# A change to a kernel

A Trainium2 kernel in Tile for eight cores. Each change is traced through the code before it is run; then its result is given, and at the end why.

## The inputs

From the reference program:

~~~python
kernel_name = 'mk_cond_resid_d1_seqx_r4_1c5ae6'
~~~

The reference program's inputs, by name, type and shape, before any split over the cores:

~~~text
x: bfloat16 [128, 64, 256]
cond_1024: bfloat16 [128, 256]
L0_cond_w_q: bfloat16 [256, 256]
L0_cond_b_q: bfloat16 [256]
L0_cond_w_k: bfloat16 [256, 256]
L0_cond_b_k: bfloat16 [256]
L0_cond_w_v: bfloat16 [256, 256]
L0_cond_b_v: bfloat16 [256]
L0_cond_w_o: bfloat16 [256, 256]
L0_cond_b_o: bfloat16 [256]
L0_cond_w_f1: bfloat16 [256, 1024]
L0_cond_b_f1: bfloat16 [1024]
L0_cond_w_f2: bfloat16 [1024, 256]
L0_cond_b_f2: bfloat16 [256]
L0_cond_w_ada: bfloat16 [256, 1536]
L0_cond_b_ada: bfloat16 [1536]
~~~

## The kernel

This version passes the check below. Parts that the changes do not touch are left out, as marked.

~~~python
import math
import numpy as np
import concourse.bass as bass
from concourse import mybir
from concourse.libnrt import PhysicalAddress, logical_to_physical_core_id
from concourse.masks import make_identity
from concourse.replica_groups import get_dma_mask_from_physical
AF = mybir.ActivationFunctionType
ALU = mybir.AluOpType
AX = mybir.AxisListType
BF = mybir.dt.bfloat16
F32 = mybir.dt.float32
D, H, HD, FF = 256, 16, 16, 1024
NT, NG, GT = 8, 4, 2
EPS = 1e-7
R = math.atanh(float(np.float32(1.0 - 1e-5)))
def _beta(a, b):
    return math.exp(math.lgamma(a) + math.lgamma(b) - math.lgamma(a + b))
BETA = _beta(HD / 2, 0.5) / _beta(D / 2, 0.5)
P0 = "D Ds E F Fs res"
P1 = "D Ds E F Fs res xs hs0 sqv"
P2 = "D Ds E res xs hs0 sqv"
P3 = "xs hs0 sqv"
BIAS = {}
def input_shard_spec():
    ax = ("core_a", "core_b", "hbm")
    return {"x": (ax, None, None), "cond_1024": (ax, None)}
class Lazy:
    def __init__(self, vb, shape_ap, chain):
        self.vb, self.shape_ap, self.chain = vb, shape_ap, chain
    def __getitem__(self, k):
        return Lazy(self.vb, self.shape_ap[k], self.chain + [("__getitem__", (k,), {})])
    def _via(self, m, a, k):
        return Lazy(self.vb, getattr(self.shape_ap, m)(*a, **k), self.chain + [(m, a, k)])
    def rearrange(self, *a, **k):
        return self._via("rearrange", a, k)
    def unsqueeze(self, *a):
        return self._via("unsqueeze", a, {})
    def to_broadcast(self, *a):
        return self._via("to_broadcast", a, {})
    def real(self):
        ap = self.vb.tile
        for m, a, k in self.chain:
            ap = getattr(ap, m)(*a, **k)
        return ap
class VBank:
    def __init__(self, kind, shape, dt, turn):
        self.kind, self.shape, self.dt, self.turn = kind, shape, dt, turn
        self.tile = None
class Op:
    __slots__ = ("eng", "m", "a", "k", "grp", "cost", "deps", "outs", "ndep", "ready", "tail", "vbs", "i", "fin", "hook", "cols", "weight", "key", "stage", "cfg", "tag", "alt")
SWITCH_NS = 109.0
FILL_COLS = 256
class Clock:
    TICK, ENTRY, SLOW, FAST, RATE, CAP = 3413.0, 3060.0, 0.84, 0.515, 1.25, 300.0
    def __init__(self):
        self.count, self.credit, self.at = {}, 0.0, 0.0
    def ns_per_column(self, t):
        return self.FAST if self.count.get(int((t - 1446.0) // self.TICK) - 1, 0.0) >= self.ENTRY else self.SLOW
    def done(self, t, cols):
        k = int((t - 1446.0) // self.TICK)
        self.count[k] = self.count.get(k, 0.0) + cols
        self.credit = min(self.credit - self.RATE * (t - self.at), self.CAP) + cols
        self.at = t
    def wanted(self, t0, t1):
        short = self.RATE * (t1 - self.at) - min(self.credit, self.CAP)
        room = (t1 - t0) * 0.9 / (self.ns_per_column(t0) * FILL_COLS)
        return max(0, int(min(short / FILL_COLS, room)))
class Order:
    LAT = {"PE": 200.0, "DVE": 135.0, "ACT": 150.0, "POOL": 90.0, "SP": 0.0}
    def __init__(self):
        self.ops, self.grp, self.log, self.when, self.stage = [], 0.0, {}, {}, "0"
        self.stream, self.turns, self.taken = "ada", {}, {}
    def turn(self, kind):
        k = (self.stream, kind)
        self.turns[k] = self.turns.get(k, -1) + 1
        return k, self.turns[k]
    @staticmethod
    def region(ap):
        if isinstance(ap, Lazy):
            return id(ap.vb), None
        t = ap.tensor
        key = t.name
        try:
            dims = [list(z) for z in ap.ap]
            p0, pn = ap.start_partition, ap.partition_size
            row = max(int(dims[0][0]), 1)
            f0 = int(ap.offset) % row
            f1 = f0 + sum(int(st) * (int(c) - 1) for st, c in dims[1:]) + 1
            return key, (p0, p0 + pn, f0, f1)
        except Exception:
            return key, (0, 128, 0, 1 << 30)
    def operands(self, m, a, k):
        def is_ap(v):
            return isinstance(v, Lazy) or (hasattr(v, "tensor") and hasattr(v, "ap"))
        outs, ins_ = [], []
        a = list(a)
        for n, v in k.items():
            if is_ap(v):
                (outs if n in ("out", "accum_out") else ins_).append(v)
        if "out" not in k:
            outs.append(a[0])
            a = a[1:]
        ins_ += [v for v in a if is_ap(v)]
        return outs, ins_
    @staticmethod
    def cost(eng, m, outs, ins_, k):
        def n(ap):
            ap = ap.shape_ap if isinstance(ap, Lazy) else ap
            r = 1
            for z in ap.shape[1:]:
                r *= int(z)
            return r
        def psum(ap):
            return isinstance(ap, Lazy)
        def bf(ap):
            return (ap.vb.dt if isinstance(ap, Lazy) else ap.dtype) == BF
        o = outs[-1] if outs else None
        full = max([n(z) for z in outs] + [n(z) for z in ins_])
        if eng == "PE":
            return max(14.0, n(outs[0]) * 0.52)
        if eng == "SP":
            return 50.0
        anyp = any(psum(z) for z in outs + ins_)
        allbf = all(bf(z) for z in outs + ins_ if n(z) > 1)
        if eng == "ACT":
            aps = sum(1 for z in (k.get("scale"), k.get("bias")) if z is not None and not isinstance(z, float))
            return 93 * aps + (max(95.0, 50 + 0.835 * full) if anyp else max(95.0, 90 + 0.85 * full)) + (93 if "accum_out" in k else 0)
        if eng == "POOL":
            return 60 + 0.9 * full if m == "memset" else 146 + (1.88 if m == "tensor_tensor" else 4.0) * full
        if m == "reciprocal":
            return 66 + 6.3 * full
        aps = sum(1 for z in ins_ if n(z) == 1)
        if m == "tensor_scalar" and allbf and not anyp and full > 8:
            return 65 + 65 * aps + 0.26 * full
        if m in ("tensor_tensor", "tensor_mul", "tensor_add", "tensor_sub") and allbf and not anyp:
            return 68 + 0.52 * full
        return 68 + 1.04 * full
    def add(self, eng, real, m, a, k, alt=None, tag=None):
        outs, ins_ = self.operands(m, a, k)
        op = Op()
        op.eng, op.m, op.a, op.k, op.grp, op.hook = eng, getattr(real, m), a, k, self.grp, None
        f = k.pop("cost_scale", 1.0) if "cost_scale" in k else 1.0
        op.cost = f * self.cost(eng, m, outs, ins_, k)
        if eng == "PE":
            full = outs[0].shape_ap if isinstance(outs[0], Lazy) else outs[0]
            op.cols = float(np.prod([int(z) for z in full.shape[1:]]))
            rows = ins_[0].shape_ap if isinstance(ins_[0], Lazy) else ins_[0]
            op.weight = op.cols * int(rows.shape[0]) / 128.0
            op.cols *= f
            up = lambda z: 32 if z <= 32 else 64 if z <= 64 else 128
# ... lines 152 to 157 left out
        op.deps, op.outs, op.i, op.stage = set(), [], len(self.ops), self.stage
# ... lines 159 to 184 left out
    def lat(self, d, o):
        if d.eng == o.eng:
            return 0.0 if d.eng in ("PE", "SP") else self.LAT[d.eng] - 5.0
        if d.eng == "SP":
            return 2200.0
        return self.LAT[d.eng]
    def plan(self, period, banks, bias):
        ops = self.ops
# ... lines 193 to 210 left out
        while todo:
            best = None
            lowest = min([slots[i] for i in range(banks) if not used[i]], default=None)
            for e, lst in ready.items():
# ... lines 215 to 217 left out
                for op in lst:
                    st = start[op.i]
                    if st < fe:
                        st = fe
                    if e == "PE" and op.cfg != cfg and st < fe + SWITCH_NS:
                        st = fe + SWITCH_NS
                    if st > lo + 40.0:
                        continue
                    ok = True
                    for vb in op.vbs:
                        if vb not in held:
                            if lowest is None or taken.get(vb.turn[0], 0) != vb.turn[1]:
                                ok = False
                                break
                            if lowest > st:
                                st = lowest
                    if ok and st <= lo + 40.0:
                        cand.append((st, op))
                        if st < lo:
                            lo = st
                if not cand or (best is not None and lo >= best[0]):
                    continue
                best = min(((c, o) for c, o in cand if c <= lo + 40.0), key=lambda z: (z[1].key, z[1].i))
            assert best is not None, "no instruction can be issued"
            st, op = best
            cost = op.cost
            if op.eng == "PE":
                t0 = max(free["PE"], 2500.0)
                count = clock.wanted(t0, st) if st > t0 else 0
                if count:
                    seq.append((None, banks, count))
                    ns = clock.ns_per_column(t0) * FILL_COLS
                    for j in range(count):
                        clock.done(t0 + ns * (j + 1), FILL_COLS)
                    st = max(st, t0 + ns * count + (SWITCH_NS if op.cfg != (128, 128) else 0.0))
                cfg = op.cfg
                cost = max(14.0 if op.cols != 1 else 26.0, op.cols * clock.ns_per_column(st))
                clock.done(st + cost, op.weight)
            new = []
            for vb in op.vbs:
                if vb not in held:
                    i = min((i for i in range(banks) if not used[i]), key=lambda i: slots[i])
                    used[i] = True
                    taken[vb.turn[0]] = vb.turn[1] + 1
                    held[vb] = i
                    new.append((vb, i))
            seq.append((op, new, st))
            fin = st + cost
            end = max(end, fin)
            free[op.eng] = fin
            ready[op.eng].remove(op)
            todo -= 1
            for vb in op.vbs:
                left[vb] -= 1
                freed[vb] = max(freed.get(vb, 0.0), fin + self.LAT[op.eng])
                if left[vb] == 0:
                    used[held[vb]] = False
                    slots[held[vb]] = freed[vb]
            for o in op.outs:
                start[o.i] = max(start[o.i], fin + self.lat(op, o))
                ndep[o.i] -= 1
                if ndep[o.i] == 0:
                    ready[o.eng].append(o)
        return end, seq
    def run(self, period, banks, make, fill, pooled=(), bias=lambda op: 0.0):
        for op in self.ops:
            if op.alt and (op.grp, op.tag) in pooled:
                op.eng, op.m, op.a, op.k, op.cost = op.alt
        for op in self.ops:
            for d in op.deps:
                if op.grp == 1 and d.grp == 0 and d.stage in "EF" and type(op.grp) is int: print("XDEP", op.stage, op.eng, op.m.__name__, d.stage, d.eng, d.m.__name__, [self.region(z) for z in self.operands(op.m.__name__, op.a, op.k)[0]], [self.region(z) for z in self.operands(d.m.__name__, d.a, d.k)[0]])
        for op in reversed(self.ops):
            op.tail = op.cost + max([self.lat(op, z) + z.tail for z in op.outs], default=0.0)
        end, seq = self.plan(period, banks, bias)
        for op, new, count in seq:
            if op is None:
                fill(new, count)
                continue
            for vb, i in new:
                vb.tile = make(vb, i)
            conv = lambda v: v.real() if isinstance(v, Lazy) else v
            op.m(*[conv(v) for v in op.a], **{n: conv(v) for n, v in op.k.items()})
            if op.hook:
                op.hook()
class Either:
    def __init__(self, order, dve, pool):
        self.order, self.dve, self.pool, self.tag = order, dve, pool, None
    def at(self, tag):
        self.tag = tag
        return self
    def __getattr__(self, m):
        tag = self.tag
        return lambda *a, **k: self.order.add("DVE", self.dve, m, a, k, ("POOL", getattr(self.pool, m), a, k), tag)
class Eng:
    def __init__(self, order, name, real):
        self.order, self.name, self.real_engine = order, name, real
    def __getattr__(self, m):
        return lambda *a, **k: self.order.add(self.name, self.real_engine, m, a, k)
def kernel(tc, ins, outs):
    nc = tc.nc
    od = Order()
    V, S, G, PE = Eng(od, "DVE", nc.vector), Eng(od, "ACT", nc.scalar), Eng(od, "POOL", nc.gpsimd), Eng(od, "PE", nc.tensor)
    SP = Eng(od, "SP", nc.sync)
    VG = Either(od, nc.vector, nc.gpsimd)
# ... lines 322 to 326 left out
    dr = tc.tile_pool(name="dr", bufs=1, space=bass.MemoryType.DRAM)
    with cst as C, psc as PS, dr as DR:
        def copy(tag, dst, src):
            od.add("ACT", nc.scalar, "copy", (dst, src), {}, ("DVE", nc.vector.tensor_copy, (dst, src), {}), tag)
        def mm(out_, lhsT, rhs, start, stop=True, f=1.0):
            PE.matmul(out_, lhsT, rhs, start=start, stop=stop, skip_group_check=True, cost_scale=f)
        recv = [C.tile([128, 7, GT, D], BF, name=f"recv{g}") for g in range(NG)]
        def vbank(kind, shape, dt):
            n = int(np.prod(shape[1:]))
            ax = " ".join("abcd"[: len(shape) - 1])
            like = recv[0][:].rearrange("p a b c -> p (a b c)")[0 : shape[0], 0:n].rearrange(f"p ({ax}) -> p {ax}", **dict(zip("abcd", shape[1:])))
            return Lazy(VBank(kind, shape, dt, od.turn(kind)), like, [])
        def bank(shape, dt=F32):
            return vbank("mm", shape, dt)
        LONG = ("hb0", "sbq", "sbk", "nx0", "nx1", "keo", "wv0", "xh2", "hb3", "wv1", "fv")
        class Work:
            def __init__(self, pre, ways):
                self.pre, self.ways, self.have = pre, ways, {}
            def tile(self, shape, dt, name, ways=None):
                n = f"{self.pre}{name}_{self.g % (NG if name in LONG else ways or self.ways)}"
                if n not in self.have:
                    self.have[n] = C.tile(shape, dt, name=n)
                return self.have[n]
        K, M = Work("k", 2), Work("m", 4)
        K.g = M.g = 0
        POOLED = set()
# ... lines 353 to 355 left out
        def load(tile, src, q=nc.sync, us=0.4, fixed=None):
            q.dma_start(out=tile, in_=src)
            arrive[0] += us * 1000.0
            od.when[tile.tensor.name] = fixed or arrive[0] + 1300.0
        fold = "(c p) f -> p c f"
        cond = C.tile([16, D], BF, name="cond")
        load(cond[:], ins["cond_1024"][:, :], nc.scalar, 0.0, 3600.0)
        xt = [C.tile([128, GT, D], BF, name=f"xt{g}") for g in range(NG)]
        xf = ins["x"][:, :, :].rearrange("(t b) s d -> (b s) t d", b=2)
        load(xt[0][:], xf[:, 0:GT])
        wada = [C.tile([128, 2, 512], BF, name=f"wada{j}") for j in range(3)]
        wsrc = w["w_ada"][:, :].rearrange(fold, p=128)
        load(wada[0][:], wsrc[:, :, 0:512], us=0.8)
        bada = C.tile([16, 6, D], BF, name="bada")
# ... lines 370 to 372 left out
        W = {}
        for n in "qk":
            W[n] = C.tile([128, 2, D], BF, name="w" + n)
            load(W[n][:], w["w_" + n][:, :].rearrange(fold, p=128))
        bqkvo = C.tile([128, 4, D], BF, name="bqkvo")
        nc.vector.memset(bqkvo[:], 0.0)
        Brow = {n: bqkvo[:, i] for i, n in enumerate("qkvo")}
        load(xt[1][:], xf[:, GT : 2 * GT])
        for n in "v":
            W[n] = C.tile([128, 2, D], BF, name="w" + n)
# ... lines 383 to 387 left out
        for n in "o":
            W[n] = C.tile([128, 2, D], BF, name="w" + n)
# ... lines 390 to 392 left out
        w1 = C.tile([128, 2, FF], BF, name="w1")
        load(w1[:], w["w_f1"][:, :].rearrange(fold, p=128), us=1.6)
        w2 = C.tile([128, 8, D], BF, name="w2")
        load(w2[:], w["w_f2"][:, :].rearrange(fold, p=128), us=1.6)
        b1r = C.tile([8, 128], BF, name="b1r")
        load(b1r[:], w["b_f1"][:].rearrange("(c p) -> c p", p=128), us=0.1)
        warm = C.tile([128, 256], BF, name="warm")
        nc.vector.memset(warm[:], 0.0)
        bias2 = C.tile([128, D], BF, name="bias2")
        nc.vector.memset(bias2[:], 0.0)
        load(bias2[1:2], w["b_f2"][:].unsqueeze(0), us=0.1)
        ident = C.tile([128, 128], BF, name="ident")
        make_identity(nc, ident[:])
        od.when[ident[:].tensor.name] = 2500.0
        sel = C.tile([128, 16, 64], BF, name="sel")
        S.copy(sel[:], ident[:, 0:16].unsqueeze(2).to_broadcast([128, 16, 64]))
        hind = C.tile([128, 8], BF, name="hind")
        hind32 = C.tile([128, 8], F32, name="hind32")
        V.tensor_reduce(hind32[:], ident[:].rearrange("p (a d) -> p a d", d=16), AX.X, ALU.add)
        V.tensor_copy(hind[:], hind32[:])
        mask = C.tile([128, 2], F32, name="mask")
        V.tensor_reduce(mask[:], hind32[:].rearrange("p (a b) -> p b a", b=2), AX.X, ALU.add)
        hflat = C.tile([128, 6 * 136], BF, name="hflat")
# ... lines 416 to 421 left out
        selv = C.tile([128, 2, 8], BF, name="selv")
        V.tensor_copy(selv[:], ident[:, 32:48].rearrange("p (a r) -> p r a", r=2))
        expE = C.tile([128, 4, 8, 16], BF, name="expE")
        S.copy(expE[:].rearrange("p i a d -> p (i a) d"), ident[:, 0:32].unsqueeze(2).to_broadcast([128, 32, 16]))
        facs = [C.tile([128, GT * 128], BF, name=f"fac{i}") for i in range(2)]
        for i in range(2):
            G.memset(facs[i][:], 0.0)
        pm4 = C.tile([128, 4], F32, name="pm4")
        V.tensor_reduce(pm4[:], ident[:].rearrange("p (g j) -> p j g", j=32)[:, 0:4], AX.X, ALU.add)
        selp = C.tile([128, 2, 2, 64], BF, name="selp")
        S.copy(selp[:].rearrange("p f r k -> p (f r) k"), pm4[:].unsqueeze(2).to_broadcast([128, 4, 64]))
        ones = C.tile([128, 128], BF, name="ones")
        G.memset(ones[:], 1.0)
        vaug = [C.tile([128, 4, 8, 17], BF, name=f"vaug{g}") for g in range(NG)]
        for g in range(NG):
            G.memset(vaug[g][:, :, :, 16:17], BETA)
        negm = [C.tile([128, GT, 4, 32], BF, name=f"negm{i}") for i in range(NG)]
        for i in range(NG):
            G.memset(negm[i][:], 0.0)
        ip = [C.tile([128, GT, 128], BF, name=f"ip{i}") for i in range(NG)]
# ... lines 442 to 446 left out
        condT = C.tile([128, 2, 16], BF, name="condT")
        V.tensor_copy(condT[:], ct_ps[:])
        ada = C.tile([128, 6, D], BF, name="ada")
# ... lines 450 to 458 left out
        adr = [DR.tile([16, 2, D], BF, name=f"adr{j}") for j in range(3)]
        tab = {}
        for n, j in (("sc1", 1), ("gm", 2), ("sc2", 4), ("gl", 5)):
            if j != 5:
                SP.dma_start(out=adr[j // 2][:], in_=ada[0:16, j // 2 * 2 : j // 2 * 2 + 2])
            tab[n] = C.tile([128, NT, D], BF, name="tab" + n)
# ... lines 465 to 467 left out
        od.stage = "R"
        bst = C.tile([128, NT, 6], F32, name="bst")
        mv = C.tile([128, NT, 2], F32, name="mv")
        uid = [0]
        def small(n, name, pool=None):
            uid[0] += 1
            return C.tile([128, n], F32, name=f"s_{name}_{uid[0]}")
# ... lines 475 to 497 left out
        qx, x2, Bx = (C.tile([128, NT], F32, name=z) for z in ("qx", "x2", "Bx"))
        mx = mv[:, :, 0]
        xh = [C.tile([128, GT, D], BF, name=f"xh{g}") for g in range(NG)]
# ... lines 501 to 517 left out
        od.grp = 0.7
        row_stats(1, NG)
        od.grp = 0
        od.stage = "W"
        od.stream, od.grp = "ffn", 1.0
        w1T = C.tile([128, 8, D], BF, name="w1T")
# ... lines 524 to 530 left out
        b1c = C.tile([128, 8], BF, name="b1c")
        V.tensor_copy(b1c[:], ps[:])
        gram = C.tile([128, 2, D], BF, name="gram")
        w12 = C.tile([128, 2, D], BF, name="w12")
        w1b = C.tile([128, 2], BF, name="w1b")
        for k in range(2):
            blk = slice(k * 128, k * 128 + 128)
            pg, pw = bank([128, D]), bank([128, D])
            for c in range(8):
                mm(pg[:, k * 128 :], w1T[:, c, blk], w1T[:, c, k * 128 :], start=c == 0, stop=c == 7)
            for c in range(8):
                mm(pw[:], w1T[:, c, blk], w2[:, c], start=c == 0, stop=c == 7)
            copy(f"gr{k}", gram[:, k, k * 128 :], pg[:, k * 128 :])
            if k == 0:
                pt = bank([128, 128], BF)
                PE.transpose(pt[:], gram[:, 0, 128:], ident[:])
                V.tensor_copy(gram[:, 1, 0:128], pt[:])
            copy(f"w12{k}", w12[:, k], pw[:])
            pb = bank([128, 1])
            for c in range(8):
                mm(pb[:], w1T[:, c, blk], b1c[:, c : c + 1], start=c == 0, stop=c == 7)
            V.tensor_copy(w1b[:, k : k + 1], pb[:])
        pb = bank([128, 2])
        for k in range(2):
            for c in range(8):
                mm(pb[:, k : k + 1], w2[:, c, k * 128 : k * 128 + 128], b1c[:, c : c + 1], start=k == 0 and c == 0, stop=c == 7)
        bcol = C.tile([128, 2], BF, name="bcol")
        V.tensor_copy(bcol[:], pb[:])
        pr = bank([1, D], BF)
        for k in range(2):
            PE.transpose(pr[:, k * 128 : k * 128 + 128], bcol[:, k : k + 1], ident[:])
        V.tensor_copy(bias2[0:1], pr[:])
        pb = bank([128, 1])
        for c in range(8):
            mm(pb[:], b1c[:, c : c + 1].to_broadcast([128, 128]), b1c[:, c : c + 1], start=c == 0, stop=c == 7)
        b1sq = C.tile([128, 1], F32, name="b1sq")
        V.tensor_copy(b1sq[:], pb[:])
        def modulated(g, xs, sh):
            ps = bank([128, 2, GT * 128])
            for ft in range(2):
                fs = slice(ft * 128, ft * 128 + 128)
                for t in range(GT):
                    mm(ps[:, ft, t * 128 : t * 128 + 128], xs[:, t, fs], ident[:], start=ft == 0 and t == 0, stop=False)
            for ft in range(2):
                fs = slice(ft * 128, ft * 128 + 128)
                mm(ps[:, ft], ada[:, sh, fs], sel[:, 4 * g : 4 * g + 4], start=False)
            hb = K.tile([128, 2, GT * 128], BF, name=f"hb{sh}")
            copy(f"hb{sh}", hb[:], ps[:])
            hs = K.tile([128, 2, GT * 128], BF, name=f"hs{sh}")
            VG.at(f"hs{sh}").tensor_tensor(hs[:], hb[:], hb[:], ALU.mult)
            return hb, hs
        def half_log(dst, src, scale):
            S.activation(dst, src, AF.Ln)
            S.activation(dst, dst, AF.Exp, scale=scale)
        def mobius(u, gate, base, nm):
            wv = K.tile([128, GT, D], BF, name=f"wv{nm}")
            pw = M.tile([128, 2, GT], F32, name=f"pw{nm}")
            sw, sx = small(GT, "sw"), small(GT, "sx")
            def junk(i):
                i += 6 * K.g
                return (w1[:].rearrange("p a (b d) -> p (a b) d", d=D), w2[:], w1T[:])[i // 8][:, i % 8]
            def square(tag, out_, a, scale, acc):
                od.add("ACT", nc.scalar, "activation", (out_, a, AF.Square), {"scale": scale, "accum_out": acc},
                       ("DVE", nc.vector.scalar_tensor_tensor, (out_, a, scale * scale, a, ALU.mult, ALU.mult), {"accum_out": acc}), tag)
            for t in range(GT):
                V.scalar_tensor_tensor(wv[:, t], u[t], 1.0, gate[:, t], ALU.mult, ALU.mult, accum_out=sw[:, t : t + 1])
            for t in reversed(range(GT)):
                square(f"{od.stage}u{t}", junk(t), u[t], 1.0 / R, pw[:, 0, t : t + 1])
            for t in range(GT):
                V.tensor_tensor_reduce(out=junk(2 + t), in0=base[:, t], in1=wv[:, t], scale=1.0, scalar=0.0, op0=ALU.mult, op1=ALU.add, accum_out=sx[:, t : t + 1])
                square(f"{od.stage}w{t}", junk(4 + t), wv[:, t], 1.0, pw[:, 1, t : t + 1])
            return wv, sw, sx, pw
        def affine(tag, out_, a, scale, bias):
            od.add("ACT", nc.scalar, "activation", (out_, a, AF.Identity), {"bias": bias, "scale": scale},
                   ("DVE", nc.vector.tensor_scalar, (out_, a, scale, bias, ALU.mult, ALU.add), {}), tag)
        SIDE = ("swD", "sxk", "kB", "S2", "sd2", "mean2", "xB", "nm1", "nl", "mq", "m2", "t3", "bp")
        def chain(name=""):
            return VG.at(od.stage + ("s" if name in SIDE else ""))
        def gt(a, b, op, name):
            o = small(GT, name)
            chain(name).tensor_tensor(o[:], a, b, op)
            return o[:]
        def gs(a, c0, c1, o0, o1, name):
            o = small(GT, name)
            chain(name).tensor_scalar(o[:], a, c0, c1, o0, o1)
            return o[:]
        MUL, ADD, SUB = ALU.mult, ALU.add, ALU.subtract
        def mobius_scalars(pw, floor, sx, xx2, xB):
            rat = small(2 * GT, "rat")[:].rearrange("p (a t) -> p a t", a=2)
            r0 = small(GT, "r0")[:]
            if floor is None:
                V.tensor_scalar(r0, pw[:, 0], 1.0, None, ALU.max)
            else:
                V.tensor_tensor(r0, pw[:, 0], floor, ALU.max)
            V.reciprocal(r0, r0)
            V.scalar_tensor_tensor(rat[:, 0], pw[:, 1], 1e-18, r0, ALU.max, ALU.mult)
            V.tensor_scalar(rat[:, 1], pw[:, 1], 1e-18, None, ALU.max)
            lw = small(2 * GT, "lw")[:].rearrange("p (a t) -> p a t", a=2)
            S.activation(lw, rat, AF.Ln)
            f = small(GT, "f")[:]
            S.activation(f, lw[:, 0], AF.Exp, scale=0.5)
            kpi = small(GT, "kpi")[:]
            S.activation(kpi, lw[:, 1], AF.Exp, scale=-0.5)
            S.activation(f, f, AF.Exp, scale=-2.0)
            ep = gs(f, 1.0, 1.0, MUL, ADD, "ep")
            em = gs(f, -1.0, 1.0, MUL, ADD, "em")
# ... lines 637 to 653 left out
        flr = [C.tile([128, 2, GT], F32, name=f"flr{i}") for i in range(NG)]
        of = out[:, :, :].rearrange("(r c t b) s d -> r c (b s) t d", r=8, c=NG, b=2)
        res = [None] * NG
        last = [[] for _ in range(NG)]
        def group(g):
            K.g = M.g = od.grp = od.stream = g
            ts_ = slice(2 * g, 2 * g + 2)
            od.stage = "A"
            xs = K.tile([128, GT, D], BF, name="xs")
            if g == 0:
# ... lines 664 to 668 left out
                VG.at("xs").tensor_tensor(xs[:], xh[g][:], tab["sc1"][:, ts_], ALU.mult)
# ... lines 670 to 673 left out
            icm = K.tile([128, GT * 128], F32, name="icm")
            V.tensor_scalar(icm[:], n1[:], 1.0 / (R * R), 1.0, ALU.mult, ALU.max)
            icl = K.tile([128, GT * 128], F32, name="icl")
            S.activation(icl[:], icm[:], AF.Ln)
            icr = K.tile([128, GT * 128], BF, name="icr")
# ... lines 679 to 683 left out
            for i, n in enumerate("qkv"):
# ... lines 685 to 691 left out
                sq = K.tile([128, 2, GT * 128], BF, name="sq" + n)
                sb = K.tile([128, 2, GT * 128], BF, name="sb" + n)
# ... lines 694 to 701 left out
            m1 = K.tile([48, GT * 128], F32, name="m1")
# ... lines 703 to 708 left out
            for i in (1, 0):
# ... lines 710 to 712 left out
                nx = K.tile([128, 2, GT * 128], BF, name=f"nx{i}")
# ... lines 714 to 716 left out
            keo = K.tile([128, 2, 4, 2, 64], BF, name="keo")
# ... lines 718 to 729 left out
            for pr in range(2):
                for b in range(4):
                    mm(fv_ps[64 * pr : 64 * pr + 64, b], fT[:, b * 64 : b * 64 + 64], selv[:, pr], start=b == 0)
            fv = M.tile([128, 4, 8], F32, name="fv")
            V.tensor_copy(fv[:], fv_ps[:])
# ... lines 735 to 738 left out
            )
            od.stage = "C"
            nm = negm[g]
            sc = [bank([128, 512]) for _ in range(4)]
            for ft in range(2):
                for b in range(4):
                    t, hf = divmod(b, 2)
                    for gp in range(4):
                        rg = slice(32 * gp, 32 * gp + 32)
                        co = (t * 2 + ft) * 128
                        mm(sc[gp][64 * hf : 64 * hf + 64, co : co + 128], qn[rg, ft, b * 64 : b * 64 + 64], keo[rg, ft, b], start=True, f=0.35)
            for gp in range(4):
                V.tensor_reduce(nm[:, :, gp, 0:4], sc[gp][:].rearrange("p (t j k) -> p t j k", t=GT, k=64), AX.X, ALU.max, negate=True)
            mT_ps = bank([128, GT * 128], BF)
            for t in range(GT):
                PE.transpose(mT_ps[:, t * 128 : t * 128 + 128], nm[:, t].rearrange("p g j -> p (g j)"), ident[:])
            mT = K.tile([128, GT * 128], BF, name="mT")
            copy("mT", mT[:], mT_ps[:])
            P = K.tile([128, 4, 512], BF, name="P", ways=2)
            sT = [bank([128, 512]) for _ in range(4)]
            for ft in range(2):
                for b in range(4):
                    for gp in range(4):
                        rg = slice(32 * gp, 32 * gp + 32)
                        co = (ft * 4 + b) * 64
                        mm(sT[gp][:, co : co + 64], keo[rg, ft, b], qn[rg, ft, b * 64 : b * 64 + 64], start=ft == 0 and b == 0, stop=False, f=0.35)
            for ft in range(2):
                for gp in range(4):
                    rg = slice(32 * gp, 32 * gp + 32)
                    mm(sT[gp][:, ft * 256 : ft * 256 + 256], selp[rg, ft], mT[rg], start=False, f=0.35)
            for gp in range(4):
                S.activation(P[:, gp], sT[gp][:], AF.Exp, scale=1.0 / math.sqrt(HD))
            on = K.tile([128, GT, 8, 2, 16], BF, name="on")
            obv = [bank([128, GT * 8, 17]) for _ in range(2)]
            for h in range(2):
                for b in range(4):
                    t, hf = divmod(b, 2)
                    for ft in range(2):
                        for gl in range(2):
                            gp = 2 * h + gl
                            co = (ft * 4 + b) * 64
                            for pr in range(2):
                                po = slice(64 * pr, 64 * pr + 64)
                                mm(obv[pr][64 * hf : 64 * hf + 64, t * 8 + ft * 4 + gp], P[po, gp, co : co + 64], vaug[g][po, b, ft * 4 + gp], start=True)
            rd = M.tile([128, 2, GT * 8], F32, name="rd")
            for pr in range(2):
                V.reciprocal(rd[:, pr], obv[pr][:, :, 16])
                V.tensor_mul(on[:, :, :, pr].rearrange("p t a d -> p (t a) d"), obv[pr][:, :, 0:16], rd[:, pr].unsqueeze(2).to_broadcast([128, GT * 8, 16]))
            oT_ps = bank([128, 2, GT * 128], BF)
            for ft in range(2):
                for t in range(GT):
                    PE.transpose(oT_ps[:, ft, t * 128 : t * 128 + 128], on[:, t, ft * 4 : ft * 4 + 4].rearrange("p a b d -> p (a b d)"), ident[:])
            oT = K.tile([128, 2, GT * 128], BF, name="oT")
            copy("oT", oT[:], oT_ps[:])
            ub = bank([128, GT, D])
            for t in range(GT):
                for c in range(2):
                    mm(ub[:, t], oT[:, c, t * 128 : t * 128 + 128], W["o"][:, c], start=t == 0 and c == 0, stop=False)
                mm(ub[:, t], ones[:], Brow["o"], start=False)
            u = [ub[:, t] for t in range(GT)]
            od.stage = "D"
            wv, sw, sx, pw = mobius(u, tab["gm"][:, ts_], xt[g][:], 0)
            swD = gs(sw[:], 1.0 / D, 0.0, MUL, ADD, "swD")
            nd, a1, bB = mobius_scalars(pw, None, sx[:], x2[:, ts_], Bx[:, ts_])
            l2 = small(2 * GT, "l2")[:].rearrange("p (a t) -> p a t", a=2)
            S.activation(l2, nd, AF.Ln)
            n2 = gt(l2[:, 0], l2[:, 1], SUB, "n2")
            S.activation(n2, n2, AF.Exp, scale=0.5)
            nc_ = gs(n2, EPS, 1.0 - 1e-5, ALU.max, ALU.min, "nc")
            nl = gs(n2, EPS, 2e-3, ALU.max, MUL, "nl")
            lp, lm = small(GT, "lp")[:], small(GT, "lm")[:]
            S.activation(lp, nc_, AF.Ln, bias=1.0)
            S.activation(lm, nc_, AF.Ln, bias=1.0, scale=-1.0)
            V.tensor_sub(lp, lp, lm)
            V.scalar_tensor_tensor(lp, nc_, 2.0, lp, ALU.mult, ALU.max)
# ... lines 814 to 828 left out
            rr, sd = small(GT, "rr")[:], small(GT, "sd")[:]
            S.activation(rr, q2, AF.Exp, scale=-0.5)
            S.activation(sd, q2, AF.Exp, scale=0.5)
            ca = gt(a1, rr, MUL, "ca")
            cm = gt(nm1, rr, MUL, "cm")
# ... lines 834 to 840 left out
            xh2 = K.tile([128, GT, D], BF, name="xh2")
            tmp = K.tile([128, GT, D], BF, name="tmp")
            for t in range(GT):
                tt = slice(t, t + 1)
                affine(f"Dt{t}", tmp[:, t], xt[g][:, t], ca[:, tt], cm[:, tt])
                V.scalar_tensor_tensor(xh2[:, t], wv[:, t], cb[:, tt], tmp[:, t], ALU.mult, ALU.add)
            od.stage = "E"
            xs2 = K.tile([128, GT, D], BF, name="xs2")
            VG.at("xs2").tensor_tensor(xs2[:], xh2[:], tab["sc2"][:, ts_], ALU.mult)
            hb, hs = modulated(g, xs2, 3)
            st3 = bank([128, 2, GT])
            for ft in range(2):
                for t in range(GT):
                    tk = slice(t * 128, t * 128 + 128)
                    mm(st3[:, 0, t : t + 1], hs[:, ft, tk], ones[:, 0:1], start=ft == 0 and t == 0)
                    mm(st3[:, 1, t : t + 1], hb[:, ft, tk], w1b[:, ft : ft + 1], start=False)
            pg = bank([128, 2, GT * 128])
            for ft in range(2):
                for c in range(2):
                    mm(pg[:, ft], gram[:, c, ft * 128 : ft * 128 + 128], hb[:, c], start=ft == 0 and c == 0)
            z = K.tile([128, 2, GT * 128], BF, name="z")
            V.tensor_mul(z[:], hb[:], pg[:])
            ii, fl = ip[g], flr[g]
            icg = M.tile([128, GT], F32, name="icg")
# ... lines 865 to 868 left out
            S.activation(ic2[:], icg[:], AF.Ln)
            S.activation(ii[:, :, 0], ic2[:], AF.Exp, scale=0.5)
            S.activation(ic2[:], ic2[:], AF.Exp, scale=0.5)
            s1 = gt(s1[:], ic2[:], MUL, "t1")
            t2 = gt(icg[:], b1sq[:, 0:1].to_broadcast([128, GT]), MUL, "t2")
            chain().tensor_tensor(t2, t2, s1, ADD)
            stz = bank([128, GT])
            for ft in range(2):
                for t in range(GT):
                    mm(stz[:, t : t + 1], z[:, ft, t * 128 : t * 128 + 128], ones[:, 0:1], start=ft == 0 and t == 0)
            V.tensor_tensor(t2, t2, stz[:], ADD)
            V.scalar_tensor_tensor(fl[:, 0], t2, 1.0 / (R * R), icg[:], ALU.mult, ALU.max)
            ig = small(GT, "ig")
            S.activation(ig[:], fl[:, 0], AF.Ln)
            S.activation(ii[:, :, 1], ig[:], AF.Exp, scale=0.5)
            iT_ps = bank([128, GT, 128], BF)
            for t in range(GT):
                PE.transpose(iT_ps[:, t], ii[:, t], ident[:])
            iT = K.tile([128, GT, 128], BF, name="iT")
            copy("iT", iT[:], iT_ps[:])
            ub = bank([128, GT, D])
            for t in range(GT):
                for c in range(2):
                    mm(ub[:, t], hb[:, c, t * 128 : t * 128 + 128], w12[:, c], start=t == 0 and c == 0, stop=False)
            for t in range(GT):
                mm(ub[:, t], iT[:, t], bias2[:], start=False)
            u = [ub[:, t] for t in range(GT)]
            od.stage = "F"
            wv, sw, sx, pw = mobius(u, tab["gl"][:, ts_], xh2, 1)
            sxt = gt(sx[:], sd2, MUL, "sxt")
            t3 = gt(sw[:], mean2, MUL, "t3")
            chain().tensor_tensor(sxt, sxt, t3, ADD)
            nd, a1, bB = mobius_scalars(pw, fl[:, 0], sxt, S2, xB)
            ra = small(GT, "ra")[:]
            V.reciprocal(ra, nd[:, 1])
            bp = gt(bB, ra, MUL, "bp")
            ea = gt(a1, sd2, MUL, "ea")
            em = gt(a1, mean2, MUL, "em")
            chain().tensor_tensor(ea, ea, ra, MUL)
            chain().tensor_tensor(em, em, ra, MUL)
            y = C.tile([128, GT, D], BF, name=f"y{g}")
            tmp = K.tile([128, GT, D], BF, name="tmpf")
            for t in range(GT):
                tt = slice(t, t + 1)
                affine(f"Ft{t}", tmp[:, t], xh2[:, t], ea[:, tt], em[:, tt])
                VG.at("res").tensor_tensor(tmp[:, t], tmp[:, t], xt[g][:, t], ALU.add)
                last[g].append(V.scalar_tensor_tensor(y[:, t], wv[:, t], bp[:, tt], tmp[:, t], ALU.mult, ALU.add))
            res[g] = y
        for g in range(NG):
            group(g)
        def make(vb, i):
            return PS.tile(vb.shape, vb.dt, name=f"{vb.kind}{i}", tag=f"{vb.kind}{i}")
        spare = PS.tile([128, 256], F32, name="spare")
        def fill(i, count):
            for _ in range(count):
                nc.tensor.matmul(spare[:], warm[:, 0:128], warm[:], start=True, stop=True, skip_group_check=True)
        with tc.collective(replica_groups=[list(range(8))], shared_outs=[z[:] for z in recv], sems=NG - 1 + GT) as cc:
            def gather(c, n0, n1, sem):
                tl = slice(n0, n1)
                for arm in tc.SwitchCoreId([mybir.EngineType.Pool, mybir.EngineType.SP]):
                    r = arm.logical % 8
                    root = logical_to_physical_core_id(arm.logical - r, arm.node_id_4)
                    if r == 0:
                        if sem == 0:
                            cc.wait_entry_barrier(synchronizes=[z[:] for z in recv])
                        n = 0
                        for k in range(1, 8):
                            ph = logical_to_physical_core_id(arm.logical + k, arm.node_id_4)
                            n += get_dma_mask_from_physical(ph, root).bit_count()
                        cc.wait_inc(cc.sems[sem], n, acquire=[recv[c][:, :, tl]])
                        nc.sync.dma_start(out=of[0, c][:, tl], in_=res[c][:, tl])
                        for t in range(n0, n1):
                            nc.sync.dma_start(out=of[1:8, c][:, :, t].rearrange("r p d -> p r d"), in_=recv[c][:, :, t])
                    else:
                        pa = PhysicalAddress.from_phys(root)
                        mask_ = get_dma_mask_from_physical(int(arm) % 128, root)
                        cc.remote_dma(recv[c][:, r - 1, tl], res[c][:, tl], remote_sem=cc.sems[sem],
                                      pid=pa.pnc, routing_id=pa.rid, dma_engine_mask=mask_)
            for g in range(NG):
                if g < NG - 1:
                    last[g][-1].hook = lambda g=g: gather(g, 0, GT, g)
                else:
                    for t in range(GT):
                        last[g][t].hook = lambda t=t: gather(NG - 1, t, t + 1, NG - 1 + t)
            ET = mybir.EngineType
            with tc.manual_schedule(engines={ET.PE, ET.Activation, ET.DVE, ET.Pool}):
                od.run(7000.0, 7, make, fill, POOLED, lambda op: BIAS.get((op.grp, op.stage), 0.0))
~~~

## The check

Each version is built for the chip and then run in the instruction-level simulator with its race detector on. The run must end, and the outputs must be finite and agree with the reference within bounds. A version can fail by a data race, a semaphore race, a deadlock, NaN or inf, wrong values, a read of memory that it has not written, or a refusal by the build. The simulator fills memory that was never written with NaN and refuses most reads of bytes that still belong to an earlier tile. Tile gives a tile its slot at its first write; tiles of one tag take their slots in the order in which the code first writes them, while other ready work may be reordered; a deadlock over slots is found when the kernel is built.

## Change 1, to the kernel above

~~~diff
--- before.py
+++ after.py
@@ -17,11 +17,11 @@
 def _beta(a, b):
     return math.exp(math.lgamma(a) + math.lgamma(b) - math.lgamma(a + b))
 BETA = _beta(HD / 2, 0.5) / _beta(D / 2, 0.5)
-P0 = "D Ds E F Fs res"
-P1 = "D Ds E F Fs res xs hs0 sqv"
-P2 = "D Ds E res xs hs0 sqv"
-P3 = "xs hs0 sqv"
-BIAS = {}
+P0 = "hs0 sbq sqv mT Ds D Dt1 E iT Fw1 F Fs res"
+P1 = "w1T1 w1T6 gr0 w120 xs hb0 hs0 sbk sqk sbv sqv Ds D Dt0 xs2 hs3 Fs res"
+P2 = "hs0 sqq sqv Ds D Dt0 E iT F Fs Ft0"
+P3 = "xs hb0 hs0 sbq sqq sqk sqv Dw0 D Dt0 E Fs Ft1"
+BIAS = {(0, "0"): 13412, (0, "R"): -6971, (0.7, "R"): -33128, (1, "R"): -1179, (2, "R"): 9101, (3, "R"): 2706, (1, "W"): 35, (0, "A"): 12239, (0, "B"): -19135, (0, "C"): -7450, (0, "D"): -9240, (0, "E"): -1594, (0, "F"): 75772, (1, "A"): -15878, (1, "B"): 1551, (1, "C"): -2567, (1, "D"): -7780, (1, "E"): 27007, (1, "F"): 39412, (2, "A"): 809, (2, "B"): 3798, (2, "D"): 30135, (2, "E"): 5938, (3, "A"): 9375, (3, "B"): -4578, (3, "C"): 20576, (3, "D"): 36229, (3, "E"): -11951, (3, "F"): 6705, }
 def input_shard_spec():
     ax = ("core_a", "core_b", "hbm")
     return {"x": (ax, None, None), "cond_1024": (ax, None)}
@@ -83,7 +83,7 @@
         key = t.name
         try:
             dims = [list(z) for z in ap.ap]
-            p0, pn = ap.start_partition, ap.partition_size
+            p0, pn = ap.start_partition(), ap.partition_size()
             row = max(int(dims[0][0]), 1)
             f0 = int(ap.offset) % row
             f1 = f0 + sum(int(st) * (int(c) - 1) for st, c in dims[1:]) + 1
@@ -283,9 +283,6 @@
         for op in self.ops:
             if op.alt and (op.grp, op.tag) in pooled:
                 op.eng, op.m, op.a, op.k, op.cost = op.alt
-        for op in self.ops:
-            for d in op.deps:
-                if op.grp == 1 and d.grp == 0 and d.stage in "EF" and type(op.grp) is int: print("XDEP", op.stage, op.eng, op.m.__name__, d.stage, d.eng, d.m.__name__, [self.region(z) for z in self.operands(op.m.__name__, op.a, op.k)[0]], [self.region(z) for z in self.operands(d.m.__name__, d.a, d.k)[0]])
         for op in reversed(self.ops):
             op.tail = op.cost + max([self.lat(op, z) + z.tail for z in op.outs], default=0.0)
         end, seq = self.plan(period, banks, bias)
@@ -595,7 +592,7 @@
             for t in range(GT):
                 V.scalar_tensor_tensor(wv[:, t], u[t], 1.0, gate[:, t], ALU.mult, ALU.mult, accum_out=sw[:, t : t + 1])
             for t in reversed(range(GT)):
-                square(f"{od.stage}u{t}", junk(t), u[t], 1.0 / R, pw[:, 0, t : t + 1])
+                S.activation(junk(t), u[t], AF.Square, scale=1.0 / R, accum_out=pw[:, 0, t : t + 1])
             for t in range(GT):
                 V.tensor_tensor_reduce(out=junk(2 + t), in0=base[:, t], in1=wv[:, t], scale=1.0, scalar=0.0, op0=ALU.mult, op1=ALU.add, accum_out=sx[:, t : t + 1])
                 square(f"{od.stage}w{t}", junk(4 + t), wv[:, t], 1.0, pw[:, 1, t : t + 1])
@@ -790,12 +787,12 @@
                     PE.transpose(oT_ps[:, ft, t * 128 : t * 128 + 128], on[:, t, ft * 4 : ft * 4 + 4].rearrange("p a b d -> p (a b d)"), ident[:])
             oT = K.tile([128, 2, GT * 128], BF, name="oT")
             copy("oT", oT[:], oT_ps[:])
-            ub = bank([128, GT, D])
+            ub = [bank([128, D]) for _ in range(GT)]
             for t in range(GT):
                 for c in range(2):
-                    mm(ub[:, t], oT[:, c, t * 128 : t * 128 + 128], W["o"][:, c], start=t == 0 and c == 0, stop=False)
-                mm(ub[:, t], ones[:], Brow["o"], start=False)
-            u = [ub[:, t] for t in range(GT)]
+                    mm(ub[t][:], oT[:, c, t * 128 : t * 128 + 128], W["o"][:, c], start=c == 0, stop=False)
+                mm(ub[t][:], ones[:], Brow["o"], start=False)
+            u = [ub[t][:] for t in range(GT)]
             od.stage = "D"
             wv, sw, sx, pw = mobius(u, tab["gm"][:, ts_], xt[g][:], 0)
             swD = gs(sw[:], 1.0 / D, 0.0, MUL, ADD, "swD")
@@ -886,13 +883,13 @@
                 PE.transpose(iT_ps[:, t], ii[:, t], ident[:])
             iT = K.tile([128, GT, 128], BF, name="iT")
             copy("iT", iT[:], iT_ps[:])
-            ub = bank([128, GT, D])
+            ub = [bank([128, D]) for _ in range(GT)]
             for t in range(GT):
                 for c in range(2):
-                    mm(ub[:, t], hb[:, c, t * 128 : t * 128 + 128], w12[:, c], start=t == 0 and c == 0, stop=False)
+                    mm(ub[t][:], hb[:, c, t * 128 : t * 128 + 128], w12[:, c], start=c == 0, stop=False)
             for t in range(GT):
-                mm(ub[:, t], iT[:, t], bias2[:], start=False)
-            u = [ub[:, t] for t in range(GT)]
+                mm(ub[t][:], iT[:, t], bias2[:], start=False)
+            u = [ub[t][:] for t in range(GT)]
             od.stage = "F"
             wv, sw, sx, pw = mobius(u, tab["gl"][:, ts_], xh2, 1)
             sxt = gt(sx[:], sd2, MUL, "sxt")
@@ -925,11 +922,13 @@
         with tc.collective(replica_groups=[list(range(8))], shared_outs=[z[:] for z in recv], sems=NG - 1 + GT) as cc:
             def gather(c, n0, n1, sem):
                 tl = slice(n0, n1)
+                first = not started
+                started.append(c)
                 for arm in tc.SwitchCoreId([mybir.EngineType.Pool, mybir.EngineType.SP]):
                     r = arm.logical % 8
                     root = logical_to_physical_core_id(arm.logical - r, arm.node_id_4)
                     if r == 0:
-                        if sem == 0:
+                        if first:
                             cc.wait_entry_barrier(synchronizes=[z[:] for z in recv])
                         n = 0
                         for k in range(1, 8):
@@ -944,12 +943,16 @@
                         mask_ = get_dma_mask_from_physical(int(arm) % 128, root)
                         cc.remote_dma(recv[c][:, r - 1, tl], res[c][:, tl], remote_sem=cc.sems[sem],
                                       pid=pa.pnc, routing_id=pa.rid, dma_engine_mask=mask_)
+            sent, started = [], []
+            def finished(g, t):
+                sent.append((g, t))
+                if g == NG - 1:
+                    gather(g, t, t + 1, NG - 1 + t)
+                elif len([z for z in sent if z[0] == g]) == GT:
+                    gather(g, 0, GT, g)
             for g in range(NG):
-                if g < NG - 1:
-                    last[g][-1].hook = lambda g=g: gather(g, 0, GT, g)
-                else:
-                    for t in range(GT):
-                        last[g][t].hook = lambda t=t: gather(NG - 1, t, t + 1, NG - 1 + t)
+                for t in range(GT):
+                    last[g][t].hook = lambda g=g, t=t: finished(g, t)
             ET = mybir.EngineType
             with tc.manual_schedule(engines={ET.PE, ET.Activation, ET.DVE, ET.Pool}):
-                od.run(7000.0, 7, make, fill, POOLED, lambda op: BIAS.get((op.grp, op.stage), 0.0))
+                od.run(4664.0, 7, make, fill, POOLED, lambda op: BIAS.get((op.grp, op.stage), 0.0))
~~~

### Trace

1. The hunks in order.
   - P0 to P3 and `BIAS` change: engine choice and issue priority.
   - `region` calls `start_partition()` and `partition_size()`.
   - The XDEP print goes.
   - The `u` square becomes a fixed ACT instruction writing `junk(t)` and `pw[:, 0]`.
   - The two `ub` banks, in C and in E, become two `[128, D]` banks each.
   - `gather` takes its entry barrier on the first call.
   - `finished` counts the hooks of `last[g][t]`.
   - The period becomes 4664.

2. P strings. Which alternatives do the new tags select?
   - `copy` tags (`mT`, `iT`, `hb0`, `gr0`, `w120`) swap ACT `copy` for DVE `tensor_copy`. The source is PSUM and the output is bf16 in SBUF. The Trainium skill allows VectorE to read PSUM.
   - `Dt0`, `Dt1`, `Ft0` and `Ft1` select `tensor_scalar` with `ca[:, tt]` and `cm[:, tt]`, or `ea` and `em`. Both are fp32 `[128, 1]` operands, so they share a dtype.
   - `Dw0` and `Fw1` select `scalar_tensor_tensor` on `wv[:, t]`, in SBUF, with `scale * scale` = 1.0 and `accum_out` in fp32.
   - `xs2` and `hs3` go to Pool with `xh2`, `tab["sc2"]` and `hb`, all SBUF tiles.
   - The chain tags D, E, F, Ds and Fs go to Pool on SBUF tiles, mostly `small` ones. The PSUM readers `V.tensor_mul(z[:], hb[:], pg[:])` and `V.tensor_tensor(t2, t2, stz[:], ADD)` in E stay on V, and no printed Pool instruction touches PSUM.
   - The lines that create `sqq`, `sqk`, `sbq`, `w1T1` and `w1T6` are left out; nothing is inferred about them.

3. `BIAS`. The lookup is `BIAS.get((op.grp, op.stage), 0.0)`. Group 1.0 of stage W hashes equal to `(1, "W")`, and absent keys such as `(2, "C")` give 0.0. These values feed a sort key. `(0, "F"): 75772` can put group 0's last stage behind the other groups, which matters for steps 8 and 9.

4. `region`. Formerly `p0 + pn` added two bound methods, raised, and gave `(0, 128, 0, 1 << 30)`. If they are methods, regions are now narrow. If they are not, the call raises and the wide result returns. Can a narrow region lose a real dependency?
   - `f0 = offset % row` drops the partition part, and `f1` bounds all later steps. For `nm[:, :, gp, 0:4]`, gp=1: row 256, f0 = 32, f1 = 32+128+3+1 = 164, which covers the write. The transpose of `nm[:, 0]` spans 0 to 128 and overlaps it.
   - `bias2[1:2]` has offset 256 % 256 = 0 and partitions 1 to 2, disjoint from `bias2[0:1]` as it should be. The matmul reads `bias2[:]`, partitions 0 to 128, and meets the copy into `bias2[0:1]`; the load of `bias2[1:2]` goes through `q.dma_start` directly and not through `add`.
   - `gram[:, 0, 128:]` spans 128 to 256; the copy `gram[:, 0, 0:]` spans 0 to 256 and overlaps. `gram[:, 1, 0:128]`, 256 to 384, overlaps the later read for c=1, ft=0.
   - A zero step, as in `b1c[:, c : c + 1].to_broadcast`, gives a span of one element, which is right.
   - Lazy operands still return `id(ap.vb), None`.

   The interval is a bound from above, so overlap is never understated for the printed SBUF accesses. The overlap test itself is in lines of `add` left out.

5. `junk` under narrow regions. With `i += 6 * K.g`, group 0 writes indices 0 to 5 (`w1`), group 1 writes 6 to 11 (`w1` then `w2`), group 2 writes 12 to 17 (`w2` then `w1T`), and group 3 writes 18 to 23 (`w1T`). Could scratch overwrite weights still to be read? Index 16 is `w1T[:, 0]`, elements 0 to 256. The Gram matmuls read `w1T[:, 0, blk]` in the same interval and are traced earlier, so the overlap gives a write-after-read edge. `w2[:, c]` for `pw` and `pb` is the same case. Index pairs are distinct across groups, and within one instance t covers 0..1, 2..3 and 4..5. D and F of one group repeat the indices, but nothing reads them. A lost edge here would need an interval that misses; step 4 gives none.

6. The fixed ACT square. `operands` takes `accum_out` from the keywords and `a[0]`, `junk(t)`, as outputs; `u[t]` is the input and `AF.Square` is no access pattern. `run` converts the Lazy through `v.real()`. The old primary form had the same positional arguments, and the new tags name no `Du` or `Fu`. ScalarE may read PSUM. The value is (u/R)² summed, as before.

7. The split `ub`. In C, t=0 writes `ub[0]` with `start=True` at c=0, then c=1, then the bias row; t=1 does this in its own bank. Formerly t=1 began with `start=False` in a bank already cleared. Does t=1 now begin on a clean state? `start=c == 0` fires for each t, and the skill says `first_mm` clears the whole 2 KiB bank; the banks are separate, so neither group disturbs the other. In E both t run c=0 and c=1 first, then `iT[:, t]` adds: again one start per bank.
   - Shape: `[128, D]` fp32 is 1 KiB, within a bank. `vbank` takes the rearrange `p (a) -> p a`, as for the existing `pw` of stage W.
   - Banks: seven plus `spare` make eight. The split adds one live bank during D and F. Turns n and n+1 are allocated in trace order; `ub[1]` needs one free bank after `ub[0]`. Could all seven be held by others? Held banks belong to streams whose remaining instructions may need further ones (`sc` and `sT` want four each), so exhaustion is conceivable. It would show as `assert best is not None` while the order is formed. The selection key is in lines of `plan` left out, so no trip to that state can be shown.
   - Reuse: a slot is free only when `left[vb] == 0`, so a new tile on `mm{i}` is written in emission order after the earlier tile's last access.

8. `finished`. Group 0: whichever t is emitted first makes `sent` count 1; the second makes it 2 = GT and calls `gather(0, 0, 2, 0)`. So both halves of `y0` are emitted as written before `res[c][:, tl]` is read. The old hook hung on t=1 alone, while the planner may put t=1 first. Groups 1 and 2 follow the same count. Group 3, t=0 uses semaphore 3 and t=1 semaphore 4. Five semaphores are declared, NG - 1 + GT = 5, each used once. `last[g].append(V.scalar_tensor_tensor(...))` holds two entries per group, so `last[g][t]` is in range, and `sent` and `started` exist before `od.run` calls a hook.

9. The entry barrier. If group 1 finishes first, `gather(1, 0, 2, 1)` runs with `first` true. The old test on `sem == 0` would then have put the barrier after earlier receives. `first` is computed once outside the arms, so every arm sees one value, and all cores trace one sequence. Can the root hang? SP on core 0 waits for n increments on `cc.sems[sem]`; senders with r != 0 call no `wait_inc` in their arms. The SP loads of `tab` for `gm`, `sc2` and `gl`, traced before any group, are needed by every F stage, directly or through D and E, and so precede all gathers. Each wait pairs with its own semaphore, so late group 0 changes only the order.

10. Tile reuse among groups. `tmpf` and `z` have two ways, so group 2 reuses group 0's. With group 0's F late, group 2's write depends on group 0's reads, traced earlier; group 0 depends on nothing of group 2. No cycle in the dependencies. `wv1`, `xh2`, `hb3`, `flr` and `ip` have one per group.

11. Weighing. No certain fault is found. The riskiest new access is the scratch write under narrow regions; the `f1` line, a bound from above, closes it. The remaining possibilities are bank exhaustion in the planner with the added live banks, and tags whose instructions lie in left-out lines. The forecast is that this version runs to the end with correct values.

Verdict before the run: it passes the check (chance of passing: 83 in 100).

### Result

The version passed the check.

## Why change 1 passed

A near version read memory that it had not written, or went out of bounds:

~~~text
concourse.bass_interp.WorkerFailure: Worker process crashed during simulation: 8 (exit code 1)
Worker 8 raised RuntimeError: Attempt to read data for sbuf tensor y0_330 (id: 202) accessed memory that's partially uninitialized
~~~

From that version to this one:

~~~diff
--- before.py
+++ after.py
@@ -923,9 +923,11 @@
             def gather(c, n0, n1, sem):
                 tl = slice(n0, n1)
+                first = not started
+                started.append(c)
                 for arm in tc.SwitchCoreId([mybir.EngineType.Pool, mybir.EngineType.SP]):
                     r = arm.logical % 8
                     root = logical_to_physical_core_id(arm.logical - r, arm.node_id_4)
                     if r == 0:
-                        if sem == 0:
+                        if first:
                             cc.wait_entry_barrier(synchronizes=[z[:] for z in recv])
                         n = 0
@@ -942,10 +944,14 @@
                         cc.remote_dma(recv[c][:, r - 1, tl], res[c][:, tl], remote_sem=cc.sems[sem],
                                       pid=pa.pnc, routing_id=pa.rid, dma_engine_mask=mask_)
+            sent, started = [], []
+            def finished(g, t):
+                sent.append((g, t))
+                if g == NG - 1:
+                    gather(g, t, t + 1, NG - 1 + t)
+                elif len([z for z in sent if z[0] == g]) == GT:
+                    gather(g, 0, GT, g)
             for g in range(NG):
-                if g < NG - 1:
-                    last[g][-1].hook = lambda g=g: gather(g, 0, GT, g)
-                else:
-                    for t in range(GT):
-                        last[g][t].hook = lambda t=t: gather(NG - 1, t, t + 1, NG - 1 + t)
+                for t in range(GT):
+                    last[g][t].hook = lambda g=g, t=t: finished(g, t)
             ET = mybir.EngineType
             with tc.manual_schedule(engines={ET.PE, ET.Activation, ET.DVE, ET.Pool}):
~~~

The easiest place to break was the moment a gather is emitted. The instructions run under `tc.manual_schedule`, in the order that `plan` chooses, and the new `BIAS`, P strings and split `ub` change that order. The called methods in `region`, which the near version shares, give `y[:, 0]` and `y[:, 1]` separate intervals where every access of a tile formerly had one wide interval. So nothing printed in group c's F stage still forces t=0's write of `y[:, t]` to be emitted before t=1's.

The near version hung groups 0 to 2 on `last[g][-1].hook`, that is on t=1 alone. When t=1 came first, `gather(g, 0, GT, g)` issued a read of `res[c][:, tl]` over both halves while `y[:, 0]` had no writer emitted yet. Its message fits: `y0_330` was "partially uninitialized", group 0's y with one half missing. The missing half is t=0's, since `run` calls the hook right after it emits t=1's write; the message does not name the instruction.

`elif len([z for z in sent if z[0] == g]) == GT:` holds the gather until both writers have been emitted, so the read depends on both. For the last group, each t sends only its own slice.

The same hunks replace `if sem == 0:` by `if first:`, which puts `wait_entry_barrier` in the first gather emitted, whichever group that is. No run shows this line's absence failing on its own.

On a chip. No chip run of this version is shown, and a pass in the simulator leaves that open.

The trace in hindsight. Step 8 decided it: both writes of `y0` are emitted before the gather reads them, and the near run shows the old hook's failure.

Step 9 is loose at "SP on core 0 waits for n increments": `wait_inc` by default only declares the count and holds no engine; the later reads of `recv[c][:, :, tl]`, which SP issues, wait. Its conclusion that there is no hang stands.

Step 7's bank exhaustion and step 4's narrow regions stayed open, since lines of `plan` and `add` are left out; the pass settles both for this schedule in the simulator. Step 5 rests partly on the same lines of `add`; step 2 rests partly on other left-out lines, which fill `POOLED` and make some of the tagged instructions.

Recounted and right: the `junk` indices 0 to 23, five semaphores, and 32+128+3+1 = 164.

To carry over. When a planner reorders emission and a hook sends a whole buffer, check that the hook fires after the last emitted writer, not after the writer that is last in the source.
